# A change to a kernel

A Trainium2 kernel in raw Bass. Each change is traced through the code before it is run; then its result is given, and at the end why.

## The inputs

The reference program's inputs, by name, type and shape:

~~~text
L0_attn_x: float32 [4, 512, 128]
L0_attn_W_q: float32 [128, 128]
L0_attn_b_q: float32 [128]
L0_attn_W_k: float32 [128, 128]
L0_attn_b_k: float32 [128]
L0_attn_W_v: float32 [128, 128]
L0_attn_b_v: float32 [128]
L0_attn_W_o: float32 [128, 128]
L0_attn_b_o: float32 [128]
L0_ffn_ln1_g: float32 [128]
L0_ffn_ln1_b: float32 [128]
L0_ffn_ln2_g: float32 [128]
L0_ffn_ln2_b: float32 [128]
L0_ffn_wq: float32 [128, 128]
L0_ffn_bq: float32 [128]
L0_ffn_wk: float32 [128, 128]
L0_ffn_bk: float32 [128]
L0_ffn_wv: float32 [128, 128]
L0_ffn_bv: float32 [128]
L0_ffn_wo: float32 [128, 128]
L0_ffn_bo: float32 [128]
L0_ffn_gate_w: float32 [128, 8]
L0_ffn_gate_b: float32 [8]
L0_ffn_w1: float32 [8, 128, 512]
L0_ffn_b1: float32 [8, 512]
L0_ffn_w2: float32 [8, 512, 128]
L0_ffn_b2: float32 [8, 128]
L1_attn_w_in: float32 [384, 128]
L1_attn_b_in: float32 [384]
L1_attn_w_out: float32 [128, 128]
L1_attn_b_out: float32 [128]
L1_ffn_wi_w: float32 [512, 128]
L1_ffn_wo_w: float32 [128, 512]
L1_ffn_lora_As: float32 [8, 16, 128]
L1_ffn_lora_Bs: float32 [8, 512, 16]
L1_ffn_top_k_indices: int32 [2]
L1_ffn_top_k_values: float32 [2]
~~~

## The kernel

This version passes the check below. Parts that the changes do not touch are left out, as marked.

~~~python
from contextlib import ExitStack
import concourse.bass as bass
from concourse import mybir
F32 = mybir.dt.float32
BF16 = mybir.dt.bfloat16
I32 = mybir.dt.int32
U32 = mybir.dt.uint32
ALU = mybir.AluOpType
ACT = mybir.ActivationFunctionType
AX = mybir.AxisListType.X
P = 128
NB, S = 4, 512
TB = S // P
H, DH = 16, 8
HALF = P // 2
E, F = 8, 512
FB = F // P
TOPK = 2
RANK = 16
EPS = 1e-5
SCALE = float(1.0 / DH ** 0.5)
# ... lines 22 to 29 left out
NQK = 3
VW = DH + DH + 2
VROW = H * VW + 32 - VW
TILES = 2 * TB
SLOTS = TILES + E - 1
ROW = P + 1
# ... lines 36 to 43 stand in the diff
    True: [[(i, i * P, i * P, (i + 1) * P) for i in range(TB)],
# ... lines 45 to 60 left out
NEVER = 3e38
# ... lines 62 to 69 stand in the diff
NEXT = [("stats", 0, 0.0), ("rstd", 0, 0.0), ("norm", 0, 0.35), ("hT", 0, 0.5), ("q", 0, 0.65), ("qrem", 0, 0.7),
        ("k", 0, 0.8), ("krem", 0, 0.85), ("qmid", 0, 0.9), ("kmid", 0, 1.0), ("qlo", 0, 1.0), ("klo", 0, 1.05),
# ... lines 72 to 74 left out
STACK = [(0, 0), (0, 1), (0, 2), (1, 0), (1, 3), (1, 5), (0, 3), (0, 4), (1, 1), (1, 4), (0, 5), (1, 2)]
# ... lines 76 to 82 stand in the diff
ROUTE_ALONE = [("pick", 1.1), ("rank", 1.4), ("place", 1.45), ("place", 1.65), ("place", 1.85)], 1.7, 0.005
TILE = 0.207
UNIT = 0.26
def tiles_of(hm, at):
    jobs = []
    for t in range(SLOTS):
        up = at + TILE * t
# ... lines 90 to 104 left out
def segment(batches, causal_of, jobs):
# ... lines 106 to 130 left out
        to = min(end + LEAD, len(quads))
# ... lines 132 to 153 left out
    at = len(quads)
    while due or jobs:
# ... lines 156 to 158 left out
        slot += 1
# ... lines 160 to 172 stand in the diff
        for b in range(NB):
            jobs += norms(4 * m + b, end - 10.9 + 4 * b, BESIDE if b < NB - 1 else ALONE)
        jobs += routing(2 * m, end - 6.9, ROUTE_BESIDE) + routing(2 * m + 1, end + 1.1, ROUTE_ALONE)
        jobs += [(end - 0.8, "xload", 2 * m, None), (end + 4.0, "xload", 2 * m + 1, None)]
        jobs += tiles_of(2 * m, end + 0.75) + tiles_of(2 * m + 1, end + 4.5)
        jobs += [(end + 4.05, "yload", 4 * m + b, None) for b in range(2)] + \
            [(end + 7.75, "yload", 4 * m + b, None) for b in (2, 3)]
        jobs += [(end + 4.45, "yadd", 4 * m, None), (end + 4.55, "yadd", 4 * m + 1, None)]
        if m == 0:
            jobs += beginning(4, end + 4.6)
        else:
            jobs += [(end + 8.1, "yadd", 6, None), (end + 8.15, "yadd", 7, None)]
            for b, at in enumerate((4.5, 5.4, 8.1, 9.25)):
                jobs += norms(8 + b, end + at - 0.05, ALONE)
                jobs += dense(8 + b, end + 7.75 + 4 * UNIT * b)
            jobs += beginning(12, end + 9.0)
        plan += segment(batches, causal_of, jobs)
    end, jobs = 16, []
    for b, at in enumerate((5.5, 9.5, 14.9, 17.5)):
        jobs += norms(12 + b, at, BESIDE if b < NB - 1 else ALONE)
        jobs += dense(12 + b, (14.2, 15.4, 16.9, 18.4)[b])
        jobs += [((14.2, 15.4, 16.9, 18.4)[b] + 5 * UNIT, "send", b, None)]
    return plan + segment([12, 13, 14, 15], causal_of, jobs)
def program(nc, d):
    with ExitStack() as ctx:
        def sb(name, shape, dt=F32):
            return ctx.enter_context(nc.sbuf_tensor(name, shape, dt))
        def sem(name):
            return ctx.enter_context(nc.semaphore(name))
# ... lines 202 to 207 left out
        res = sb("res", [P, NRES, TB, ROW])
# ... lines 209 to 213 left out
        hTa = sb("hTa", [P, 2, S])
        minus_half = sb("minus_half", [P, TB])
        hT = sb("hT", [P, S])
# ... lines 217 to 234 left out
        on = sb("on", [P, TB, P])
        onT = sb("onT", [P, S])
        upd = sb("upd", [P, TB, P])
        upd2 = onT[:, :].rearrange("p (i c) -> p i c", i=TB)
        stage = sb("stage", [P, 6 * S])
        identf = sb("identf", [P, P])
        identb = sb("identb", [P, P], BF16)
        mask_q = sb("mask_q", [P, 2, 2, P], BF16)
        mask_k = sb("mask_k", [P, 2, 2, P], BF16)
# ... lines 244 to 260 stand in the diff
        pref = sb("pref", [P, TILES, E])
        score = sb("score", [P, TILES, E])
# ... lines 263 to 270 left out
        more = sb("more", [P, E, TILES])
        ntile = sb("ntile", [P, E])
        first = sb("first", [P, E])
# ... lines 274 to 281 left out
        pad_number = sb("pad_number", [P, SLOTS], U32)
# ... lines 283 to 289 stand in the diff
        YALL_AT = XS_AT + SLOTS * ROW
# ... lines 291 to 295 left out
        mid_e = stage[:, 4 * S:6 * S].rearrange("p (a b c) -> p a b c", a=2, c=P)
# ... lines 297 to 312 stand in the diff
        const_first = sem("const_first")
        const_done = sem("const_done")
# ... lines 315 to 322 stand in the diff
        x_folded = sem("x_folded")
# ... lines 324 to 328 left out
        a_full = sem("a_full")
        a_free = sem("a_free")
        b_full = sem("b_full")
        b_free = sem("b_free")
# ... lines 333 to 355 left out
        y_loaded = [sem(f"y_loaded{b}") for b in range(NB)]
# ... lines 357 to 415 stand in the diff
                at_a[ev] = ordinal["a"]
# ... lines 417 to 438 left out
        def need(eng, s, n):
            key = (eng.engine, s.name)
            if n > known.get(key, 0):
                eng.wait_ge(s, n)
                known[key] = n
        block = ctx.enter_context(nc.Block())
        def pair_of(k):
            return ps[:, 2 * (k % 2):2 * (k % 2) + 2, :]
        def a_tiles(k):
            return ps[:, 2 * (k % 2), :].rearrange("p (i c) -> p i c", c=P)
        def b_bank(o):
            return ps[:, first_b + o % nbanks_b, :]
        def b_tiles(o):
            return b_bank(o).rearrange("p (i c) -> p i c", c=P)
# ... lines 453 to 464 left out
        def need_x(eng, l):
            if 8 <= l < 12:
                need(eng, x_moe, 4 + l % NB + 1)
            else:
# ... lines 469 to 474 stand in the diff
            return divmod(number_of(hm, t) - back, SLOTS) if number_of(hm, t) >= back else None
        def last_batch(hm):
# ... lines 477 to 495 left out
        def pe_program(pe):
            for ev in plan:
                name, n, at = ev
                w = batch[n]["w"] if name in ATTENTION else None
                if name in A_JOBS:
                    ka = at_a[ev]
# ... lines 502 to 505 left out
                if name == "hT":
                    need(pe, at_norm, n + 1)
                    for i in range(TB):
                        ins = pe.transpose(b_tiles(o)[:, i, :], lnx[:, i, :], identf[:, :])
# ... lines 510 to 519 stand in the diff
                elif name == "p1":
# ... lines 521 to 572 left out
                elif name == "out":
                    need(pe, b_free, at_b[("onT", n, None)] + 1)
                    for i in range(TB):
                        ins = pe.matmul(a_tiles(ka)[:, i, :], onT[:, i * P:(i + 1) * P], w["wo"], start=True, stop=True)
                    ins.then_inc(a_full, 1)
                elif name == "lT":
                    pe.wait_ge(ln_norm, n + 1)
                    for i in range(TB):
                        ins = pe.transpose(b_tiles(o)[:, i, :], rows_of(n)[:, i, :], identf[:, :])
# ... lines 582 to 590 stand in the diff
                    pe.wait_ge(picked, n + 1)
# ... lines 592 to 616 left out
                elif name in ("fu0", "fu1"):
                    kx = int(name[2])
                    need(pe, a_free, at_a[("flip", FLIPS - 1, None)] + 1)
                    need(pe, b_free, at_b[("lT", n, None)] + 1)
                    pe.matmul(pair_of(ka)[:, 0, :] if kx else b_bank(o), wk[:, kx, at * P:(at + 1) * P], hTa[:, n % 2, :],
                              start=True, stop=True).then_inc(a_full if kx else b_full, 1)
                elif name == "fdn":
                    for k_ in range(FB):
                        pe.wait_ge(mid_done, FB * (n - 8) + k_ + 1)
                        for i in range(TB):
# ... lines 627 to 654 stand in the diff
                if name in ATTENTION:
                    N = batch[n]
                    w = N["w"]
                if name in B_JOBS:
                    o = at_b[ev]
                    need(a, b_full, o + 1)
# ... lines 661 to 673 stand in the diff
                                 scale=scale).then_inc(b_free, 1)
                elif name in ("qmid", "kmid"):
                    c_ = 0 if name == "qmid" else 1
                    need(a, rem_done[c_], n + 1)
                    a.activation(parts[:, c_, 1, :], q32[:, c_, :], ACT.Copy).then_inc(mid_cast[c_], 1)
# ... lines 679 to 681 left out
                elif name == "p2":
# ... lines 683 to 688 left out
                    for s in range(2):
                        need(a, b_full, o + s + 1)
                        a.activation(pt[:, k_ % NPT, S * s:S * s + width], b_bank(o + s)[:, 0:width],
                                     ACT.Exp).then_inc(b_free, 1)
                elif name == "evac":
                    need(a, pv_done, at_pv[final_pv(n, 2 * at + 1)] + 1)
                    if at_evac[(n, at)]:
# ... lines 696 to 702 stand in the diff
                        need(a, a_full, at_a[("out", n - 1, None)] + 1)
                        need(a, guard_done, 2 * N["guards"])
                    a.activation(onT[:, :], b_bank(o), ACT.Copy).then_inc(b_free, 1)
                elif name == "lT":
# ... lines 707 to 713 stand in the diff
                        a.activation(hTa[:, n % 2, :], b_bank(o), ACT.Copy).then_inc(b_free, 1)
                elif name == "tt":
                    if tile_before(n, at, 2):
                        need(a, b_full, at_b[("up", *tile_before(n, at, 2))] + 1)
                    a.activation(hTm[:, number_of(n, at) % 2, :], b_bank(o)[:, 0:P], ACT.Identity, bias=gcol[:, 3:4],
                                 scale=gcol[:, 2:3]).then_inc(b_free, 1)
                elif name == "up":
# ... lines 721 to 726 left out
                    ins.then_inc(b_free, 1)
                elif name == "fu0":
                    need(a, a_free, at_a[("dn", 2, SLOTS - 1)] + 1)
                    need(a, mid_done, FB * (n - 8) + at - 1)
                    a.activation(relu[:, at % 2, :], b_bank(o), ACT.Relu).then_inc(b_free, 1)
                elif name == "pads":
# ... lines 733 to 745 stand in the diff
            return eng.memset(va[i][:, :, :], 0.0)
        def one_value(eng, i, odd):
            pairs = va[i][:, :, 0:VW * H].rearrange("p k (o s c) -> p k o s c", o=2, c=VW)
            return eng.memset(pairs[:, :, odd, :, DH + 9 * odd:DH + 9 * odd + 1], 1.0)
# ... lines 750 to 753 left out
        def dve_program(v):
# ... lines 755 to 765 left out
            for ev in plan:
                name, n, at = ev
                if name in ATTENTION:
                    N = batch[n]
                    w = N["w"]
                if name in A_JOBS:
                    ka = at_a[ev]
                    need(v, a_full, ka + 1)
                if name == "stats":
# ... lines 775 to 788 left out
                        v.bn_stats(a_stats[:, j, :], tile(x, N["b"], j)).then_inc(at_stat, 1)
# ... lines 790 to 795 stand in the diff
                        need(v, b_full, at_b[("hT", n - 1, None)] + 1)
                    r_ = a_rstd2[:, :] if w["moe"] else a_rstd[:, n % NB, :]
                    for j in range(TB):
# ... lines 799 to 810 stand in the diff
                    zeros_between(v, 1).then_inc(cleared, 1)
                    ones_below(v, 1).then_inc(cleared, 1)
                elif name == "v":
# ... lines 814 to 819 stand in the diff
                        half = VW * H // 2
                        dst = va[n % 2][:, :, half * odd:half * (odd + 1)].rearrange("p k (s c) -> p k s c", c=VW)
                        for u in range(2):
# ... lines 823 to 830 stand in the diff
                    g, c_, t = at
                    need(v, m_parts, 4 * (at_quad[(n, g)] - 1))
                    if w["causal"]:
                        width = max(col + k1 - k0 for _, col, k0, k1 in PASS1[True][c_])
                        v.tensor_reduce(blockm[:, g % 2, :, t, PLACES[c_]],
                                        pair_of(ka)[:, :, 0:width].rearrange("p s (b c) -> p s b c", c=P), AX, ALU.max,
                                        negate=True).then_inc(a_free, 1)
# ... lines 838 to 845 left out
                elif name == "o":
# ... lines 847 to 853 left out
                    for odd in range(2):
                        g = 2 * at + odd
                        ins = v.tensor_tensor(on[:, :, 32 * g:32 * g + 32].rearrange("p i (j e) -> p i j e", e=DH),
# ... lines 857 to 859 left out
                                              .broadcast_to([P, TB, 4, DH]), ALU.mult)
                    ins.then_inc(a_free, 1)
# ... lines 862 to 868 stand in the diff
                        v.tensor_scalar(upd2[:, :, :], upd[:, :, :], 0.0, None, ALU.max).then_inc(guard_done, 1)
                        v.wait_ge(guard_done, 2 * N["guards"] + 1)
                        v.scalar_tensor_tensor(upd[:, :, :], upd[:, :, :], 0.0, upd2[:, :, :], ALU.min,
                                               ALU.add).then_inc(guard_done, 1)
# ... lines 873 to 886 left out
                elif name == "lnorm":
# ... lines 888 to 892 left out
                    src = res[:, n % NRES, :, 0:P] if n < 8 else tiles(x, n % NB)
                    for j in range(TB):
                        ins = v.tensor_scalar(rows_of(n)[:, j, :], src[:, j, :], l_mv[:, n % 2, j, 0:1],
# ... lines 896 to 905 stand in the diff
                    need(v, const_done, NCONST)
# ... lines 907 to 937 left out
                elif name == "place":
                    need(v, placed, n + 1)
                    step(v.tensor_tensor(last_e[:, :], first[:, :], ntile[:, :], ALU.add))
                    v.tensor_tensor(owner_c[:, :, :], count[0:1, :].rearrange("p (t o) -> p t o", o=1)
                                    .broadcast_to([1, SLOTS, E - 1]),
                                    last_e[0:1, 0:E - 1].rearrange("p (o e) -> p o e", o=1)
                                    .broadcast_to([1, SLOTS, E - 1]), ALU.is_ge).then_inc(owner_step, 1)
                    v.wait_ge(owner_step, 3 * n + 1)
                    v.tensor_reduce(ownerf[:, :], owner_c[:, :, :], AX, ALU.add).then_inc(owner_step, 1)
                    v.wait_ge(owner_step, 3 * n + 2)
                    v.tensor_copy(owner[:, SLOTS * (n % 2):SLOTS * (n % 2 + 1)], ownerf[:, :]).then_inc(owner_step, 1)
# ... lines 949 to 955 stand in the diff
                    v.tensor_copy(we[:, number_of(n, at) % NWE, :], experts[:, bass.ds(next_expert[n], 1), :]
# ... lines 957 to 971 left out
                elif name == "fu1":
# ... lines 973 to 976 left out
                    v.tensor_scalar(mid[:, at, :], pair_of(ka)[:, 0, :], 0.0, tkv[:, 1:2], ALU.max,
                                    ALU.mult).then_inc(a_free, 1)
                    need(v, a_free, ka + 1)
                    need(v, b_free, at_b[("fu0", n, at)] + 1)
                    v.scalar_tensor_tensor(mid[:, at, :], relu[:, at % 2, :], tkv[:, 0:1], mid[:, at, :], ALU.mult,
                                           ALU.add).then_inc(mid_done, 1)
                elif name == "fdn":
# ... lines 984 to 1003 stand in the diff
# ... lines 1004 to 1062 left out
        def pool_program(g_):
            for ev in plan:
                name, n, at = ev
                if name in ATTENTION:
                    N = batch[n]
                    w = N["w"]
                if name == "rstd":
# ... lines 1070 to 1077 left out
                    if w["moe"]:
# ... lines 1079 to 1083 left out
                        g_.tensor_scalar(a_tmp[:, :], a_tmp[:, :], EPS, None, ALU.add).then_inc(at_rstd, 1)
# ... lines 1085 to 1087 left out
                        g_.tensor_tensor(a_rstd2[:, :], a_tmp[:, :], r_, ALU.mult).then_inc(at_rstd, 1)
                elif name == "keep":
# ... lines 1090 to 1096 stand in the diff
                            g_.tensor_scalar(res[:, i % NRES, j, 0:P], tile(x, N["b"], j), a_mv[:, n % NB, j, 0:1],
                                             a_rstd[:, n % NB, j:j + 1], ALU.subtract, ALU.mult).then_inc(h_kept, 1)
# ... lines 1099 to 1105 left out
                elif name == "split":
# ... lines 1107 to 1113 left out
                    src = negm[:, at % 2].rearrange("p s t i -> p s (t i)")
# ... lines 1115 to 1122 left out
                elif name == "out":
# ... lines 1124 to 1129 left out
                    dst = res[:, N["moes"] % NRES, :, 0:P] if w["moe"] else tiles(x, N["b"])
# ... lines 1131 to 1138 left out
                elif name == "scatter":
# ... lines 1140 to 1144 left out
                    g_.indirect_dma_start(d["sorted"][n], bass.IndirectOffsetOnAxis(pos[:, n % 2, at:at + 1], 0),
                                          res[:, i % NRES, at % TB, :], None).then_inc(rows_sorted[i % NB], 16)
                elif name == "ysend":
                    r = number_of(n, at) % NY
                    g_.wait_ge(a_free, at_a[("dn", n, at)] + 1)
                    g_.indirect_dma_start(d["y_rows"][n], bass.IndirectOffsetOnAxis(numbers_y[:, r:r + 1], 0),
                                          ysb[:, r, :], None).then_inc(y_sent[r], 16)
        def sync_program(sp):
# ... lines 1153 to 1162 stand in the diff
                    for s in range(2):
# ... lines 1164 to 1187 stand in the diff
                    elif n == 2:
# ... lines 1189 to 1191 left out
                    for b in (0, 1):
                        sp.wait_ge(rows_sorted[2 * (n % 2) + b], 16 * TB * (n // 2 + 1))
# ... lines 1194 to 1196 left out
                elif name == "yload":
                    hm, b = n // 2, n % NB
# ... lines 1199 to 1206 left out
        def stack(eng, n, at):
# ... lines 1208 to 1219 left out
            dst, src = (qs, ks)[c_][n % NQK], parts[:, c_, part, :]
            if p_ < NPROD - 1:
                eng.dma_start(dst[p_:P:DH, :, :], src).then_inc(qk_loaded, 16)
                return
            for s in range(2):
                eng.dma_start(dst[HALF * s + p_:HALF * s + p_ + DH * (DH - 1):DH, :, :],
                              src[HALF * s:HALF * (s + 1) - DH]).then_inc(qk_loaded, 16)
# ... lines 1227 to 1248 stand in the diff
            sp.wait_ge(m_loaded, len(at_m) * 32)
        @block.gpsimd
        def _(g_):
# ... lines 1252 to 1269 left out
        @block.vector
# ... lines 1271 to 1306 stand in the diff
    d["out"] = nc.dram_tensor("out_dram", shape, F32, kind="ExternalOutput").ap()
    program(nc, d)
    return run_bass_kernel_spmd(nc, [arrays], core_ids=[0]).results[0]["out_dram"]
~~~

## The check

Each version is built for the chip and then run in the instruction-level simulator with its race detector on. The run must end, and the outputs must be finite and agree with the reference within bounds. A version can fail by a data race, a semaphore race, a deadlock, NaN or inf, wrong values, a read of memory that it has not written, or a refusal by the build. The simulator fills memory that was never written with NaN and refuses most reads of bytes that still belong to an earlier tile. The race detector takes semaphore waits and drains, with what follows from them, as order. Queue order serves between TensorE's matmuls and transposes, except in the row-tile case below; on another engine it does not order a compute instruction's write after an earlier compute instruction's read, whatever the distance. It also counts as data races, when nothing orders them, two engines on one PSUM bank and 32-partition quadrant, reads included; two matmuls from different row tiles of one tiling mode into one bank and quadrant; and two Pool instructions in which different Q7 cores both read or both write the same 16 partitions, the cores being counted from each operand's start partition. A wait on an engine's compute instruction covers its earlier compute instructions. Most reads of SBUF or PSUM bytes last written under another tensor's name are refused, padding included.

## Change 1, to the kernel above

~~~diff
--- before.py
+++ after.py
@@ -36,8 +36,11 @@
 NRES = 3
 NWE = 3
 NY = 8
-FLIPS = 2 + 2 * TOPK
+FLIPS = TOPK
 WE = 2 * F + FB + P
+C_FIRST = 2 * P + 6 + 4
+C_NEXT = C_FIRST + 4 * P + 2 * E + TOPK
+C_ALL = C_NEXT + 12 * P
 TWO_ONES = 1.0019378662109375
 PASS1 = {
     False: [[(i, 0, 0, S)] for i in range(TB)],
@@ -62,8 +65,10 @@
 LEAD = 2.0
 PREP = [("stats", 7.6), ("rstd", 7.55), ("norm", 7.1), ("hT", 6.9), ("q", 6.7), ("qrem", 6.65), ("k", 6.5),
         ("krem", 6.45), ("qmid", 6.3), ("kmid", 6.1), ("qlo", 6.05), ("klo", 5.9), ("v", 3.0), ("keep", -3.0)]
-HEAD = [("stats", 0), ("rstd", 0), ("norm", 0), ("hT", 0), ("q", 0), ("qrem", 0), ("k", 0), ("krem", 0), ("qmid", 0),
-        ("kmid", 0), ("qlo", 0), ("klo", 0), ("clear", 0), ("v", 0), ("stats", 1), ("rstd", 1), ("norm", 1)]
+HEAD = [("stats", 0), ("rstd", 0), ("norm", 0), ("stats", 1), ("rstd", 1), ("clear", 0), ("hT", 0), ("q", 0), ("qrem", 0),
+        ("k", 0), ("krem", 0), ("qmid", 0), ("kmid", 0), ("qlo", 0), ("klo", 0), ("v", 0), ("norm", 1)]
+HEAD_STACK = [(0, 0), (0, 1), (0, 2), (1, 0), (1, 3), (1, 5), (0, 3), (0, 4), (1, 1), (1, 4), (0, 5), (1, 2)]
+ON_ACT = [(1, 5), (1, 1), (1, 4), (1, 2)]
 SECOND = [("hT", 1.4), ("q", 1.3), ("qrem", 1.25), ("k", 1.15), ("krem", 1.1), ("qmid", 1.0), ("kmid", 0.9), ("qlo", 0.85),
           ("klo", 0.8), ("v", -1.0), ("keep", -7.0)]
 SECOND_STACK, SECOND_EVERY = 1.2, 0.2
@@ -76,7 +81,7 @@
 STACK_FROM, STACK_EVERY = 6.4, 0.25
 M_LATER = 4
 V_LATER = 2
-LOADS_FIRST, LOADS_FROM, LOADS_EVERY = 8, 3.1, 0.25
+LOADS_FROM, LOADS_EVERY = 3.1, 0.5
 BESIDE = [("lstats", 0.35), ("lrstd", 0.35), ("xfold", 0.55), ("lnorm", 0.8), ("lT", 1.3), ("gate", 1.7)]
 ALONE = [("lstats", 0.15), ("lrstd", 0.15), ("xfold", 0.25), ("lnorm", 0.55), ("lT", 0.8), ("gate", 1.05)]
 ROUTE_BESIDE = [("pick", 2.0), ("rank", 2.5), ("place", 2.7), ("place", 2.9), ("place", 3.1)], 3.2, 0.15
@@ -160,13 +165,12 @@
         at += 1 / 8
     assert done1 == len(pass1)
     return out
-def schedule(causal_of, loads):
-    first = [(-100.0, name, k, None) for name, k in HEAD] + [(-50.0, "stack", 0, which) for which in STACK]
+def schedule(causal_of):
+    first = [(-100.0, name, k, None) for name, k in HEAD] + [(-50.0, "stack", 0, which) for which in HEAD_STACK]
     first += [(at, "setup", i, None) for i, at in enumerate(SETUPS)]
-    first += [(-200.0 if i < LOADS_FIRST else LOADS_FROM + (i - LOADS_FIRST) * LOADS_EVERY, "load", i, None)
-              for i in range(loads)]
-    first += [(-0.9, "wflip", 0, None), (2.9, "gates", 0, None), *[(4.0 + hm, "pads", hm, None) for hm in range(4)], (8.0, "late", 0, None), (8.6, "late", 1, None)]
-    first += [(14.2 + 0.15 * f, "flip", f, None) for f in range(FLIPS)] + [(15.2, "perm", 0, None)]
+    first += [(LOADS_FROM + e * LOADS_EVERY, "load", e, None) for e in range(E)]
+    first += [*[(4.0 + hm, "pads", hm, None) for hm in range(4)], (8.0, "late", 0, None), (8.6, "late", 1, None)]
+    first += [(14.2 + 0.3 * f, "flip", f, None) for f in range(FLIPS)]
     plan = []
     for m, (batches, end) in enumerate((([0, 1, 2, 3], 16), ([4, 5, 6, 7, 8, 9, 10, 11], 32))):
         jobs = first if m == 0 else [(-0.6, "yadd", 2, None), (-0.5, "yadd", 3, None)]
@@ -244,17 +248,13 @@
         eye = sb("eye", [P, TB, HALF], BF16)
         ones_col = sb("ones_col", [P, 1])
         zero_col = sb("zero_col", [P, 1])
-        wraw = sb("wraw", [P, 8, P])
-        wT = sb("wT", [P, 4, P])
-        wperm = sb("wperm", [P, 6, P])
-        bcol = sb("bcol", [P, 6])
+        wpk = sb("wpk", [P, C_ALL])
         bcols = sb("bcols", [P, 6])
-        bvb = sb("bvb", [P, 3, P])
-        bob = sb("bob", [P, 3, P])
-        gcol = sb("gcol", [P, 4])
+        bcol, gcol = wpk[:, 2 * P:2 * P + 6], wpk[:, 2 * P + 6:C_FIRST]
+        gw_at = C_FIRST + 4 * P
+        gw, gbb = wpk[:, gw_at:gw_at + E], wpk[:, gw_at + E:gw_at + 2 * E]
+        tkv = wpk[:, gw_at + 2 * E:C_NEXT]
         experts = sb("experts", [P, E, WE])
-        gw = sb("gw", [P, E])
-        gbb = sb("gbb", [P, E])
         logit = sb("logit", [P, TILES, E])
         lmax = sb("lmax", [P, TILES])
         pref_i = sb("pref_i", [P, TILES, E], I32)
@@ -283,7 +283,6 @@
         wk = sb("wk", [P, TOPK, F])
         wo2 = sb("wo2", [P, FB, P])
         idx = sb("idx", [1, TOPK], I32)
-        tkv = sb("tkv", [P, TOPK])
         ptf = pt[:, :, :].rearrange("p a c -> p (a c)")
         we = ptf[:, 0:NWE * WE].rearrange("p (a c) -> p a c", c=WE)
         XS_AT = NWE * WE
@@ -297,16 +296,13 @@
         hTm = sb("hTm", [P, 2, P])
         relu = stage[:, 0:2 * S].rearrange("p (a c) -> p a c", a=2)
         mid = stage[:, 2 * S:6 * S].rearrange("p (a c) -> p a c", a=FB)
-        wi_raw = stage[:, 0:F].rearrange("p (a c) -> p a c", c=P)
-        wo_raw = stage[:, F:2 * F]
-        loA = stage[0:RANK, 2 * F:2 * F + TOPK * P].rearrange("p (a c) -> p a c", a=TOPK)
-        loB = stage[:, 1280:1280 + TOPK * FB * RANK].rearrange("p (a b c) -> p a b c", a=TOPK, b=FB)
-        loBT = stage[0:RANK, 1408:1408 + TOPK * F].rearrange("p (a c) -> p a c", a=TOPK)
+        lo = stage[0:RANK, 0:TOPK * (P + F)].rearrange("p (a c) -> p a c", a=TOPK)
         wiT = stage[:, 2432:2432 + F]
-        w_in = res[:, :, :, :].rearrange("p a b c -> p (a b c)")[:, 0:4 * P].rearrange("p (a c) -> p a c", c=P)
         x_loaded = sem("x_loaded")
         w_loaded = sem("w_loaded")
+        w_next = sem("w_next")
         w_rest = sem("w_rest")
+        experts_loaded = sem("experts_loaded")
         ffn_loaded = sem("ffn_loaded")
         idx_loaded = sem("idx_loaded")
         lora_loaded = sem("lora_loaded")
@@ -315,8 +311,6 @@
         cleared = sem("cleared")
         x_rest = sem("x_rest")
         set_dve = sem("set_dve")
-        w_in_loaded = sem("w_in_loaded")
-        gates_loaded = sem("gates_loaded")
         ln_stat = sem("ln_stat")
         ln_rstd = sem("ln_rstd")
         ln_norm = sem("ln_norm")
@@ -357,59 +351,24 @@
         out_done = sem("out_done")
         SETUP_COUNTS = [3, 1, 1, 7, 4, 9]
         NCONST = sum(SETUP_COUNTS)
-        W = [
-            dict(wq=wperm[:, 0, :], wk=wperm[:, 1, :], wv=wraw[:, 2, :], wo=wraw[:, 3, :], n=0,
-                 g=gcol[:, 0:1], b=gcol[:, 1:2], causal=False, moe=True, nan_guard=False),
-            dict(wq=wperm[:, 2, :], wk=wperm[:, 3, :], wv=wraw[:, 6, :], wo=wraw[:, 7, :], n=1,
-                 g=ones_col[:, :], b=zero_col[:, :], causal=True, moe=False, nan_guard=False),
-            dict(wq=wperm[:, 4, :], wk=wperm[:, 5, :], wv=wT[:, 2, :], wo=wT[:, 3, :], n=2,
-                 g=ones_col[:, :], b=zero_col[:, :], causal=True, moe=False, nan_guard=True),
-        ]
+        def layer(n, at_q, at_v, **more):
+            c = [wpk[:, at:at + P] for at in (at_q, at_q + P, at_v, at_v + P, at_v + 2 * P, at_v + 3 * P)]
+            return dict(wq=c[0], wk=c[1], wv=c[2], wo=c[3], bv=c[4], bo=c[5], n=n, **more)
+        W = [layer(0, 0, C_FIRST, g=gcol[:, 0:1], b=gcol[:, 1:2], causal=False, moe=True, nan_guard=False)] + \
+            [layer(1 + j, C_NEXT + 6 * P * j, C_NEXT + 6 * P * j + 2 * P, g=ones_col[:, :], b=zero_col[:, :], causal=True,
+                   moe=False, nan_guard=bool(j)) for j in range(2)]
         batch = [dict(b=n % NB, w=W[w]) for n, w in enumerate([0] * 4 + [1] * 4 + [0] * 4 + [2] * 4)]
         for n, N in enumerate(batch):
             N["moes"] = sum(M["w"]["moe"] for M in batch[:n])
             N["guards"] = sum(M["w"]["nan_guard"] for M in batch[:n])
         causal_of = [N["w"]["causal"] for N in batch]
-        wl = []
-        w_in_loads = [(w_in[:, 0:3, :], d["L1_attn_w_in"].rearrange("(a p) d -> p a d", p=P)),
-                      (w_in[:, 3, :], d["L1_attn_w_out"])]
-        gates = [(gw[:, :], d["L0_ffn_gate_w"]), (gbb[:, :], d["L0_ffn_gate_b"].partition_broadcast(P))]
-        rest = [(experts[:, e, 0:F], d["L0_ffn_w1"][e]) for e in range(E)]
-        b_in = d["L1_attn_b_in"]
-        def weight(j, n):
-            return wraw[:, j, :], d[n]
-        def projection_bias(c_, v_):
-            o = v_.rearrange("(t s e) -> s e t", s=2, e=DH)
-            return [(bcol[64 * s:64 * s + 64, c_:c_ + 1], o[s]) for s in range(2)]
-        wl += [weight(0, "L0_ffn_wq")] + projection_bias(0, d["L0_ffn_bq"])
-        wl += [weight(1, "L0_ffn_wk")] + projection_bias(1, d["L0_ffn_bk"])
-        wl += [weight(2, "L0_ffn_wv"), weight(3, "L0_ffn_wo")]
-        for j, n in enumerate(("L0_attn_W_q", "L0_attn_W_k", "L0_attn_W_v", "L0_attn_W_o")):
-            rest.append(weight(4 + j, n))
-        for c_, v_ in enumerate((d["L0_attn_b_q"], d["L0_attn_b_k"], b_in[0:P], b_in[P:2 * P])):
-            rest += projection_bias(2 + c_, v_)
-        for j, v_ in enumerate((d["L0_ffn_bv"], d["L0_attn_b_v"], b_in[2 * P:3 * P])):
-            (rest if j else wl).append((bvb[:, j, :], v_.partition_broadcast(P)))
-        for j, v_ in enumerate((d["L0_ffn_bo"], d["L0_attn_b_o"], d["L1_attn_b_out"])):
-            (rest if j else wl).append((bob[:, j, :], v_.partition_broadcast(P)))
-        for j, n in enumerate(("L0_ffn_ln1_g", "L0_ffn_ln1_b", "L0_ffn_ln2_g", "L0_ffn_ln2_b")):
-            (gates if j > 1 else wl).append((gcol[:, j:j + 1], d[n].rearrange("(p o) -> p o", o=1)))
-        rest += [
-            *[(experts[:, e, F:2 * F].rearrange("p (a h) -> p a h", h=P),
-               d["L0_ffn_w2"][e].rearrange("(a p) h -> p a h", p=P)) for e in range(E)],
-            *[(experts[:, :, 2 * F + a:2 * F + a + 1],
-               d["L0_ffn_b1"][:, a * P:(a + 1) * P].rearrange("e (p o) -> p e o", o=1))
-              for a in range(FB)],
-            (experts[:, :, 2 * F + FB:WE], d["L0_ffn_b2"].partition_broadcast(P)),
-            (tkv[:, :], d["L1_ffn_top_k_values"].partition_broadcast(P)),
-        ]
         at_a, at_b, at_step, at_pv, at_m, at_evac, at_quad, pv_of_step = {}, {}, {}, {}, {}, {}, {}, {}
         ordinal = dict(a=0, b=0)
         ATTENTION = ("stats", "rstd", "norm", "keep", "hT", "q", "k", "v", "qrem", "krem", "qmid", "kmid", "qlo", "klo",
                      "clear", "stack", "p1", "split", "m", "p2", "pv", "evac", "o", "onT", "out")
         A_JOBS = ("p1", "v", "o", "out", "gate", "rank", "dn", "fu1", "fdn", "flip")
-        B_JOBS = ("p2", "hT", "q", "k", "m", "onT", "lT", "tt", "up", "fu0", "wflip")
-        plan = schedule(causal_of, len(rest))
+        B_JOBS = ("p2", "hT", "q", "k", "m", "onT", "lT", "tt", "up", "fu0")
+        plan = schedule(causal_of)
         for ev in plan:
             name = ev[0]
             if name in A_JOBS:
@@ -469,6 +428,8 @@
                 need(eng, x_attn, attention_of(l) + 1)
         def last_use(l):
             return ("gate", l, None) if l < 8 else ("fu1", l, FB - 1)
+        def need_layer(eng, n):
+            need(eng, w_rest if n >= 4 else w_next, 16)
         def number_of(hm, t):
             return hm * SLOTS + t
         def tile_before(hm, t, back):
@@ -510,10 +471,12 @@
                     ins.then_inc(b_full, 1)
                 elif name in ("q", "k"):
                     need(pe, b_free, at_b[("hT", n, None)] + 1)
-                    need(pe, set_dve, 10 if n >= 4 else 0)
+                    need(pe, w_loaded, 16)
+                    need(pe, w_rest, 16 if n >= 4 else 0)
                     pe.matmul(b_bank(o), w["w" + name], hT[:, :], start=True, stop=True).then_inc(b_full, 1)
                 elif name == "v":
                     need(pe, b_free, at_b[("hT", n, None)] + 1)
+                    need_layer(pe, n)
                     for i in range(TB):
                         ins = pe.matmul(a_tiles(ka)[:, i, :], hT[:, i * P:(i + 1) * P], w["wv"], start=True, stop=True)
                     ins.then_inc(a_full, 1)
@@ -582,9 +545,8 @@
                     ins.then_inc(b_full, 1)
                 elif name == "gate":
                     need(pe, b_free, at_b[("lT", n, None)] + 1)
-                    need(pe, gates_loaded, 16 * len(gates))
                     for i in range(TB):
-                        ins = pe.matmul(pair_of(ka)[:, 0, i * E:(i + 1) * E], hTa[:, n % 2, i * P:(i + 1) * P], gw[:, :],
+                        ins = pe.matmul(pair_of(ka)[:, 0, i * E:(i + 1) * E], hTa[:, n % 2, i * P:(i + 1) * P], gw,
                                         start=True, stop=True)
                     ins.then_inc(a_full, 1)
                 elif name == "rank":
@@ -627,28 +589,10 @@
                             ins = pe.matmul(a_tiles(ka)[:, i, :], mid[:, k_, i * P:(i + 1) * P], wo2[:, k_, :],
                                             start=(k_ == 0 and i == 0), stop=(k_ == FB - 1), skip_group_check=True)
                     ins.then_inc(a_full, 1)
-                elif name == "wflip":
-                    pe.wait_ge(w_in_loaded, 32)
-                    for i in range(4):
-                        ins = pe.transpose(b_tiles(o)[:, i, :], w_in[:, i, :], identf[:, :])
-                    ins.then_inc(b_full, 1)
                 elif name == "flip":
-                    pe.wait_ge(ffn_loaded, 32)
-                    if n < 2:
-                        for i in range(FB):
-                            ins = pe.transpose(a_tiles(ka)[:, i, :], (wi_raw[:, i, :], wo_raw[:, i * P:(i + 1) * P])[n],
-                                               identf[:, :])
-                        ins.then_inc(a_full, 1)
-                    elif n < 2 + TOPK:
-                        need(pe, lora_loaded, 32 * TOPK)
-                        for i in range(FB):
-                            ins = pe.transpose(a_tiles(ka)[0:RANK, i, :], loB[:, n - 2, i, :], identf[:, :])
-                        ins.then_inc(a_full, 1)
-                    else:
-                        kx = n - 2 - TOPK
-                        need(pe, a_free, at_a[("flip", 2 + kx, None)] + 1)
-                        pe.matmul(pair_of(ka)[:, 0, :], loA[:, kx, :], loBT[:, kx, :], start=True,
-                                  stop=True).then_inc(a_full, 1)
+                    need(pe, lora_loaded, 16 * (n + 1))
+                    pe.matmul(pair_of(ka)[:, 0, :], lo[:, n, 0:P], lo[:, n, P:P + F], start=True,
+                              stop=True).then_inc(a_full, 1)
         def act_program(a):
             for ev in plan:
                 name, n, at = ev
@@ -661,13 +605,14 @@
                 if name == "hT":
                     if n:
                         need(a, a_full, at_a[("v", n - 1, None)] + 1)
+                    need(a, w_loaded, 16)
                     a.activation(hT[:, :], b_bank(o), ACT.Identity, bias=w["b"], scale=w["g"]).then_inc(b_free, 1)
                 elif name in ("q", "k"):
                     c_ = 0 if name == "q" else 1
                     col = 2 * w["n"] + c_
                     scale = SCALE if name == "q" else 1.0
                     need(a, lo_done[c_], n)
-                    need(a, set_dve, 10 if n >= 4 else 0)
+                    need(a, set_dve, 2)
                     a.activation(q32[:, c_, :], b_bank(o), ACT.Identity, bias=bcols[:, col:col + 1], scale=scale)
                     need(a, qk_loaded, n * STACKED)
                     a.activation(parts[:, c_, 0, :], b_bank(o), ACT.Identity, bias=bcols[:, col:col + 1],
@@ -696,7 +641,7 @@
                         need(a, a_full, at_a[round_before(n, at)] + 1)
                     a.activation(ot[:, :], pv_bank, ACT.Copy).then_inc(pv_free, 1)
                 elif name == "stack":
-                    if at[0] == 1 and n == 0:
+                    if n == 0 and at in ON_ACT:
                         stack(a, n, at)
                 elif name == "onT":
                     if n:
@@ -707,7 +652,6 @@
                     if n >= 2:
                         need(a, a_full, at_a[last_use(n - 2)] + 1)
                     if n < 8:
-                        need(a, gates_loaded, 16 * len(gates))
                         a.activation(hTa[:, n % 2, :], b_bank(o), ACT.Identity, bias=gcol[:, 3:4],
                                      scale=gcol[:, 2:3]).then_inc(b_free, 1)
                     else:
@@ -733,13 +677,10 @@
                     need(a, const_done, NCONST)
                     a.dma_start(d["sorted"][n].rearrange("(t p) c -> p t c", p=P), sorted_rows[0])\
                         .then_inc(prefilled, 16)
-                elif name == "wflip":
-                    a.activation(wT[:, :, :].rearrange("p a c -> p (a c)"), b_bank(o), ACT.Copy).then_inc(b_free, 1)
         def first_weights(v):
-            v.wait_ge(w_loaded, 16 * len(wl))
-            scale_biases(v, 0, 2)
-            for j in range(2):
-                stacking_order(v, j, wraw[:, j, :])
+            v.wait_ge(w_loaded, 16)
+            v.tensor_copy(bcols[:, 1:6:2], bcol[:, 1:6:2]).then_inc(set_dve, 1)
+            v.tensor_scalar(bcols[:, 0:6:2], bcol[:, 0:6:2], SCALE, None, ALU.mult).then_inc(set_dve, 1)
         def ones_below(eng, i):
             return eng.memset(ks[i][:, :, :].rearrange("p t c -> p (t c)").bitcast(F32), TWO_ONES)
         def empty_values(eng, i):
@@ -790,6 +731,12 @@
                     need(v, at_stat, 8 * n + 4)
                     for j in range(TB):
                         v.bn_aggr(a_mv[:, n % NB, j, :], a_stats[:, j, :]).then_inc(at_stat, 1)
+                    if n == 0:
+                        first_weights(v)
+                        empty_values(v, 0).then_inc(cleared, 1)
+                        v.wait_ge(cleared, 2)
+                        one_value(v, 0, 0).then_inc(cleared, 1)
+                        one_value(v, 0, 1).then_inc(cleared, 1)
                 elif name == "norm":
                     need(v, at_rstd, rstd_steps(n + 1))
                     if n:
@@ -799,12 +746,6 @@
                         ins = v.tensor_scalar(lnx[:, j, :], tile(x, N["b"], j), a_mv[:, n % NB, j, 0:1], r_[:, j:j + 1],
                                               ALU.subtract, ALU.mult)
                     ins.then_inc(at_norm, 1)
-                    if n == 0:
-                        first_weights(v)
-                        empty_values(v, 0).then_inc(cleared, 1)
-                        v.wait_ge(cleared, 2)
-                        one_value(v, 0, 0).then_inc(cleared, 1)
-                        one_value(v, 0, 1).then_inc(cleared, 1)
                 elif name in ("krem", "klo") and n in (0, 4, 12):
                     remainder(v, name, n)
                 elif name == "clear":
@@ -814,6 +755,7 @@
                     if n == 0:
                         v.wait_ge(cleared, CLEARED)
                     need(v, const_done, 3 if n else 0)
+                    need_layer(v, n)
                     if n >= 2:
                         need(v, pv_done, at_pv[final_pv(n - 2, 3)] + 1)
                     for odd in range(2):
@@ -823,8 +765,8 @@
                             c0 = 64 * u + 32 * odd
                             ins = v.tensor_tensor(dst[:, :, 4 * u:4 * u + 4, 9 * odd:9 * odd + DH],
                                                   a_tiles(ka)[:, :, c0:c0 + 32].rearrange("p i (j e) -> p i j e", e=DH),
-                                                  bvb[:, w["n"]:w["n"] + 1, c0:c0 + 32]
-                                                  .rearrange("p o (j e) -> p o j e", e=DH).broadcast_to([P, TB, 4, DH]),
+                                                  w["bv"][:, c0:c0 + 32]
+                                                  .rearrange("p (o j e) -> p o j e", o=1, e=DH).broadcast_to([P, TB, 4, DH]),
                                                   ALU.add)
                     ins.then_inc(a_free, 1)
                 elif name == "p1":
@@ -862,7 +804,7 @@
                 elif name == "out":
                     if n:
                         need(v, x_attn, n)
-                    bo = bob[:, w["n"]:w["n"] + 1, :].broadcast_to([P, TB, P])
+                    bo = w["bo"].rearrange("p (o c) -> p o c", o=1).broadcast_to([P, TB, P])
                     v.tensor_tensor(upd[:, :, :], a_tiles(ka), bo, ALU.add).then_inc(a_free, 1)
                     if w["nan_guard"]:
                         need(v, a_free, ka + 1)
@@ -896,10 +838,9 @@
                                               l_rstd[:, n % 2, j:j + 1], ALU.subtract, ALU.mult)
                     ins.then_inc(ln_norm, 1)
                 elif name == "gate":
-                    need(v, gates_loaded, 16 * len(gates))
                     half = slice(TB * (n % 2), TB * (n % 2) + TB)
                     v.tensor_tensor(logit[:, half, :], pair_of(ka)[:, 0, 0:TB * E].rearrange("p (i e) -> p i e", e=E),
-                                    gbb[:, :].rearrange("p (o e) -> p o e", o=1).broadcast_to([P, TB, E]),
+                                    gbb.rearrange("p (o e) -> p o e", o=1).broadcast_to([P, TB, E]),
                                     ALU.add).then_inc(a_free, 1)
                 elif name == "pick":
                     need(v, a_free, at_a[("gate", 2 * n + 1, None)] + 1)
@@ -949,7 +890,7 @@
                     v.wait_ge(owner_step, 3 * n + 3)
                     next_expert[n] = expert_of(v, n, 0)
                 elif name == "lay":
-                    need(v, w_rest, 16 * len(rest))
+                    need(v, experts_loaded, 16 * E)
                     need(v, pv_done, at_pv[final_pv(last_batch(n), 3)] + 1)
                     if tile_before(n, at, NWE):
                         need(v, a_free, at_a[("dn", *tile_before(n, at, NWE))] + 1)
@@ -984,20 +925,9 @@
                     v.scalar_tensor_tensor(tiles(x, n % NB), a_tiles(ka), 0.5, tiles(x, n % NB), ALU.mult,
                                            ALU.add).then_inc(a_free, 1)
                 elif name == "flip":
-                    if n < 2:
-                        v.tensor_copy((wiT, wo2[:, :, :].rearrange("p a c -> p (a c)"))[n],
-                                      pair_of(ka)[:, 0, :]).then_inc(a_free, 1)
-                    elif n < 2 + TOPK:
-                        v.tensor_copy(loBT[:, n - 2, :], pair_of(ka)[0:RANK, 0, :]).then_inc(a_free, 1)
-                    else:
-                        need(v, a_free, at_a[("flip", 0, None)] + 1)
-                        v.tensor_tensor(wk[:, n - 2 - TOPK, :], pair_of(ka)[:, 0, :], wiT, ALU.add).then_inc(a_free, 1)
-                elif name == "perm":
-                    need(v, w_rest, 16 * len(rest))
-                    need(v, b_free, at_b[("wflip", 0, None)] + 1)
-                    scale_biases(v, 2, 6)
-                    for j, src in enumerate((wraw[:, 4, :], wraw[:, 5, :], wT[:, 0, :], wT[:, 1, :])):
-                        stacking_order(v, 2 + j, src)
+                    if n == 0:
+                        need(v, ffn_loaded, 32)
+                    v.tensor_tensor(wk[:, n, :], pair_of(ka)[:, 0, :], wiT, ALU.add).then_inc(a_free, 1)
         def later_constants(g_, piece):
             done = [sum(SETUP_COUNTS[:piece])]
             def const(ins):
@@ -1090,7 +1020,6 @@
                     if w["moe"]:
                         i = N["moes"]
                         need(g_, at_rstd, rstd_steps(n + 1))
-                        need(g_, b_free, at_b[("wflip", 0, None)] + 1)
                         if i >= NRES:
                             need(g_, rows_sorted[(i - NRES) % NB], 16 * TB * ((i - NRES) // NB + 1))
                         for j in range(TB):
@@ -1153,10 +1082,9 @@
             for ev in plan:
                 name, n, at = ev
                 if name == "load":
-                    dst, src = rest[n]
-                    sp.dma_start(dst, src, allow_slow_non_contiguous=True).then_inc(w_rest, 16)
+                    sp.dma_start(experts[:, n, :], d["experts"][n]).then_inc(experts_loaded, 16)
                 elif name == "stack":
-                    if not (at[0] == 1 and n == 0):
+                    if not (n == 0 and at in ON_ACT):
                         stack(sp, n, at)
                 elif name == "m":
                     need(sp, b_free, at_b[ev] + 1)
@@ -1164,24 +1092,20 @@
                         r0 = HALF * s + ROWS
                         sp.dma_start(qs[n % NQK][r0:r0 + MROWS, 2 * at:2 * at + 2, :],
                                      mrow[24 * s:24 * s + 24, :]).then_inc(m_loaded, 16)
-                elif name == "gates":
-                    for dst, src in gates:
-                        sp.dma_start(dst, src, allow_slow_non_contiguous=True).then_inc(gates_loaded, 16)
                 elif name == "late":
                     if n == 0:
                         sp.dma_start(idx[:, :], d["L1_ffn_top_k_indices"].rearrange("(o k) -> o k", o=1))\
                             .then_inc(idx_loaded, 16)
                         sp.wait_ge(prefilled, 16 * 4)
-                        sp.dma_start(wi_raw, d["L1_ffn_wi_w"].rearrange("(a p) h -> p a h", p=P)).then_inc(ffn_loaded, 16)
-                        sp.dma_start(wo_raw, d["L1_ffn_wo_w"]).then_inc(ffn_loaded, 16)
+                        sp.dma_start(wiT, d["ffn"][:, 0:F]).then_inc(ffn_loaded, 16)
+                        sp.dma_start(wo2[:, :, :].rearrange("p a c -> p (a c)"), d["ffn"][:, F:2 * F])\
+                            .then_inc(ffn_loaded, 16)
                         continue
                     sp.wait_ge(idx_loaded, 16)
                     for kx in range(TOPK):
                         which = sp.value_load(idx[0:1, kx:kx + 1], min_val=0, max_val=E - 1)
-                        sp.dma_start(loA[:, kx, :], d["L1_ffn_lora_As"][bass.ds(which, 1), :, :]
-                                     .rearrange("o r h -> (o r) h")).then_inc(lora_loaded, 16)
-                        sp.dma_start(loB[:, kx, :, :], d["L1_ffn_lora_Bs"][bass.ds(which, 1), :, :]
-                                     .rearrange("o (a p) r -> p (o a) r", p=P)).then_inc(lora_loaded, 16)
+                        sp.dma_start(lo[:, kx, :], d["lora"][bass.ds(which, 1), :, :].rearrange("o r h -> (o r) h"))\
+                            .then_inc(lora_loaded, 16)
                 elif name == "xload":
                     if n == 0:
                         need(sp, a_free, at_a[("flip", FLIPS - 1, None)] + 1)
@@ -1227,22 +1151,14 @@
             for s in range(2):
                 eng.dma_start(dst[HALF * s + NPROD:HALF * s + NPROD + 1, :, :],
                               src[HALF * (s + 1) - DH:HALF * (s + 1)]).then_inc(qk_loaded, 16)
-        def scale_biases(v, c0, c1):
-            v.tensor_copy(bcols[:, c0 + 1:c1:2], bcol[:, c0 + 1:c1:2]).then_inc(set_dve, 1)
-            v.tensor_scalar(bcols[:, c0:c1:2], bcol[:, c0:c1:2], SCALE, None, ALU.mult).then_inc(set_dve, 1)
-        def stacking_order(v, j, src):
-            v.tensor_copy(wperm[:, j, :].rearrange("p (s e t) -> p s e t", s=2, e=DH),
-                          src.rearrange("p (t s e) -> p s e t", s=2, e=DH)).then_inc(set_dve, 1)
         out_t = d["out"].rearrange("b (i p) h -> b p i h", p=P)
         @block.sync
         def _(sp):
             x_tiles = d["L0_attn_x"].rearrange("b (i p) d -> p (b i) d", p=P)
             sp.dma_start(x[:, 0:TB, :], x_tiles[:, 0:TB, :]).then_inc(x_loaded, 16)
-            for dst, src in wl:
-                sp.dma_start(dst, src, allow_slow_non_contiguous=True).then_inc(w_loaded, 16)
+            sp.dma_start(wpk[:, C_FIRST:C_NEXT], d["weights"][:, C_FIRST:C_NEXT]).then_inc(w_next, 16)
             sp.dma_start(x[:, TB:TB * NB, :], x_tiles[:, TB:, :]).then_inc(x_rest, 16)
-            for dst, src in w_in_loads:
-                sp.dma_start(dst, src).then_inc(w_in_loaded, 16)
+            sp.dma_start(wpk[:, C_NEXT:C_ALL], d["weights"][:, C_NEXT:C_ALL]).then_inc(w_rest, 16)
             sync_program(sp)
             sp.wait_ge(out_done, 16 * NB)
             sp.wait_ge(qk_loaded, len(batch) * STACKED)
@@ -1271,36 +1187,57 @@
         def _(v):
             ones_below(v, 0).then_inc(cleared, 1)
             dve_program(v)
-        SET_DVE = 2 + 2
         @block.scalar
         def _(a):
+            a.dma_start(wpk[:, 0:C_FIRST], d["weights"][:, 0:C_FIRST]).then_inc(w_loaded, 16)
             a.wait_ge(const_first, NFIRST)
             a.activation(a_tmp[:, 0:1], zero_col[:, :], ACT.Exp).then_inc(table_loaded, 1)
-            a.wait_ge(w_loaded, 16 * len(wl))
-            a.wait_ge(set_dve, SET_DVE)
             act_program(a)
         @block.tensor
         def _(pe):
             pe.wait_ge(const_first, NFIRST)
-            pe.wait_ge(w_loaded, 16 * len(wl))
-            pe.wait_ge(set_dve, SET_DVE)
             pe_program(pe)
-NAMES = ["L0_attn_x", "L0_attn_W_q", "L0_attn_b_q", "L0_attn_W_k", "L0_attn_b_k", "L0_attn_W_v", "L0_attn_b_v",
-         "L0_attn_W_o", "L0_attn_b_o", "L0_ffn_ln1_g", "L0_ffn_ln1_b", "L0_ffn_ln2_g", "L0_ffn_ln2_b", "L0_ffn_wq",
-         "L0_ffn_bq", "L0_ffn_wk", "L0_ffn_bk", "L0_ffn_wv", "L0_ffn_bv", "L0_ffn_wo", "L0_ffn_bo", "L0_ffn_gate_w",
-         "L0_ffn_gate_b", "L0_ffn_w1", "L0_ffn_b1", "L0_ffn_w2", "L0_ffn_b2", "L1_attn_w_in", "L1_attn_b_in",
-         "L1_attn_w_out", "L1_attn_b_out", "L1_ffn_wi_w", "L1_ffn_wo_w", "L1_ffn_lora_As", "L1_ffn_lora_Bs",
-         "L1_ffn_top_k_indices", "L1_ffn_top_k_values"]
 def kernel(**inputs):
     import concourse.bacc as bacc
     import numpy as np
     from concourse.bass_utils import run_bass_kernel_spmd
+    a = {name: np.ascontiguousarray(value) for name, value in inputs.items()}
+    w_in, b_in = a["L1_attn_w_in"], a["L1_attn_b_in"]
+    def heads_first(t):
+        return t.reshape(*t.shape[:-1], H // 2, 2, DH).swapaxes(-3, -2).swapaxes(-2, -1).reshape(t.shape)
+    def everywhere(v):
+        return np.broadcast_to(v, (P, v.shape[-1]))
+    projections = [(a["L0_ffn_wq"], a["L0_ffn_wk"], a["L0_ffn_wv"], a["L0_ffn_wo"]),
+                   (a["L0_attn_W_q"], a["L0_attn_W_k"], a["L0_attn_W_v"], a["L0_attn_W_o"]),
+                   (w_in[0:P].T, w_in[P:2 * P].T, w_in[2 * P:3 * P].T, a["L1_attn_w_out"].T)]
+    biases = [(a["L0_ffn_bq"], a["L0_ffn_bk"], a["L0_ffn_bv"], a["L0_ffn_bo"]),
+              (a["L0_attn_b_q"], a["L0_attn_b_k"], a["L0_attn_b_v"], a["L0_attn_b_o"]),
+              (b_in[0:P], b_in[P:2 * P], b_in[2 * P:3 * P], a["L1_attn_b_out"])]
+    columns = [heads_first(projections[0][0]), heads_first(projections[0][1])]
+    columns += [heads_first(biases[j][c]).reshape(P, 1) for j in range(3) for c in range(2)]
+    columns += [a[f"L0_ffn_ln{i}_{c}"].reshape(P, 1) for i in (1, 2) for c in ("g", "b")]
+    columns += [projections[0][2], projections[0][3], everywhere(biases[0][2]), everywhere(biases[0][3]),
+                a["L0_ffn_gate_w"], everywhere(a["L0_ffn_gate_b"]), everywhere(a["L1_ffn_top_k_values"])]
+    for j in (1, 2):
+        columns += [heads_first(projections[j][0]), heads_first(projections[j][1]), projections[j][2],
+                    projections[j][3], everywhere(biases[j][2]), everywhere(biases[j][3])]
+    packed = {
+        "L0_attn_x": a["L0_attn_x"],
+        "weights": np.concatenate(columns, axis=1),
+        "experts": np.concatenate([a["L0_ffn_w1"], a["L0_ffn_w2"].reshape(E, FB, P, P).swapaxes(1, 2).reshape(E, P, F),
+                                   a["L0_ffn_b1"].reshape(E, FB, P).swapaxes(1, 2),
+                                   np.broadcast_to(a["L0_ffn_b2"].reshape(E, 1, P), (E, P, P))], axis=2),
+        "ffn": np.concatenate([a["L1_ffn_wi_w"].T,
+                               a["L1_ffn_wo_w"].T.reshape(FB, P, P).swapaxes(0, 1).reshape(P, F)], axis=1),
+        "lora": np.concatenate([a["L1_ffn_lora_As"], a["L1_ffn_lora_Bs"].swapaxes(1, 2)], axis=2),
+        "L1_ffn_top_k_indices": a["L1_ffn_top_k_indices"],
+    }
     nc = bacc.Bacc("TRN2", target_bir_lowering=False, num_devices=1)
     arrays, d = {}, {}
-    for name in NAMES:
-        a = np.ascontiguousarray(inputs[name])
-        arrays[f"in_{name}"] = a
-        d[name] = nc.dram_tensor(f"in_{name}", a.shape, mybir.dt.from_np(a.dtype), kind="ExternalInput").ap()
+    for name, value in packed.items():
+        value = np.ascontiguousarray(value)
+        arrays[f"in_{name}"] = value
+        d[name] = nc.dram_tensor(f"in_{name}", value.shape, mybir.dt.from_np(value.dtype), kind="ExternalInput").ap()
     shape = inputs["L0_attn_x"].shape
     for name, rows, cols in (("sorted", SLOTS * P, ROW), ("y_rows", (TILES + SLOTS) * P, P)):
         d[name] = [nc.dram_tensor(f"{name}{hm}", (rows, cols), F32, kind="Internal").ap() for hm in range(4)]
~~~

### Trace

1. Hunks in order.
- Constants: FLIPS goes from 6 to 2. C_FIRST = 256+10 = 266, C_NEXT = 266+512+16+2 = 796, C_ALL = 796+1536 = 2332.
- HEAD runs stats 1 and rstd 1 before hT 0. HEAD_STACK and ON_ACT divide the first stacking DMAs between SP and ACT.
- Schedule: eight expert loads, two flips, no wflip, gates or perm.
- SBUF: wpk replaces wraw, wT, wperm, bcol, bvb, bob, gcol, gw, gbb and tkv. `lo` takes stage[0:16, 0:1280], and wiT stays at stage 2432:2944.
- Semaphores: w_next and experts_loaded added, w_in_loaded and gates_loaded removed.
- PE, ACT and DVE: weight waits move into the jobs; flip becomes one matmul and one add. first_weights moves from norm 0 to stats 0.
- Pool: keep loses its wait on wflip.
- SP: packed loads; `late` issues wiT, wo2 and two lora DMAs.
- Host: packing in numpy.

2. Is there room? Removed floats per partition: 1024+512+768+6+384+384+4+8+8+2 = 3100. Added: 2332. The footprint shrinks.

3. Do the packed columns match the views? The first block is wq 0:128, wk 128:256, bcol 256:262, gcol 262:266. The next is wv 266:394, wo 394:522, bv 522:650, bo 650:778, gw 778:786, gbb 786:794, tkv 794:796. `layer(0, 0, C_FIRST)` produces exactly these starts. Layer 1 begins at 796 and layer 2 at 1564, six blocks of 128 each, ending at 2332. `heads_first` turns (t s e) into (s t e) and then (s e t), the order of the removed stacking_order. Values hold.

4. Do the other packed arrays match? Expert rows hold w1 (512), w2 as (p a h) (512), b1 as 4 columns and b2 as 128, in all 1156 = WE. The ffn array holds wi transposed, then wo transposed and blocked as [p, a, h], which replaces the two PE transposes. A lora row is 128+512 = 640 columns on 16 partitions, two of them making 1280. The flip matmul has K=16, M=128, N=512: one PSUM bank, with both operands starting at partition 0. Legal.

5. Who waits for the wpk bytes?
- PE q and k: `need(pe, w_loaded, 16)`, with w_rest from n=4. PE v: need_layer, before out 0 and gate 0, so wo and gw are covered by w_next.
- ACT hT: w_loaded, which also covers gcol in lT and tt. ACT bcols: set_dve 2, both increments, after DVE has waited for w_loaded.
- DVE v: need_layer, which covers bv, bo, gbb and tkv. For n from 8 to 11, layer 0 data was already waited for at n<4.
Each of these three semaphores carries a single DMA of 16, so no part of another transfer can fill the count.

6. Does the new HEAD overwrite a_rstd2 early? Norm 0 reads a_rstd2, and Pool's rstd 1 writes it. Norm 0 still precedes stats 1 in HEAD, so no order cycle appears. Pool's own wait lies in lines 1070 to 1077, left out. Nothing printed points to a fault.

7. Does moving first_weights upset `cleared`? DVE issues ones_below(0), then empty_values(0), waits for 2, then writes the one columns. The sequence is the old one, earlier in the queue. Any other increments to `cleared` before that wait would be in left-out lines and are not guessed at. The clear job still precedes v 0.

8. Do the stacking DMAs still total the same? ON_ACT picks four of the twelve for ACT, and the complement test sends eight to SP: `if n == 0 and at in ON_ACT` against `if not (n == 0 and at in ON_ACT)`. Each runs once, so STACKED is preserved. The source waits are inside stack(), partly left out; it already served SP for both q and k at n>0.

9. Is wiT safe with an earlier DMA write? The write follows `sp.wait_ge(prefilled, 16 * 4)`, which covers the padding DMAs. DVE flip 0 waits for ffn_loaded 32, the total of its two DMAs. wo2 is read by PE fdn after fu0's wait on flip 1's a_free, and DVE reached that increment only after ffn_loaded 32. SP's xload 0 waits for the last flip before the MoE data moves. That chain holds.

10. Removed waits: keep's wait protected w_in inside res, and w_in is gone. `lay` now waits for experts_loaded 128, which is all eight loads. These close.

11. The lora loads. SP runs, for kx = 0 and 1:
`sp.dma_start(lo[:, kx, :], ...).then_inc(lora_loaded, 16)`.
No wait on lora_loaded stands between them; value_load only reads idx. Both can be in flight, total 32. The PE waits with
`need(pe, lora_loaded, 16 * (n + 1))`,
so flip 0 waits for 16 and flip 1 for 32. The removed code waited for `32 * TOPK` = 64, all four transfers.

12. Can the 16 at flip 0 be met by something other than transfer 0? The Trainium skill, in "DMA: Bandwidth & Descriptors", says that a DMA's increments come separately from its engines and that two in-flight DMAs sharing one semaphore can fill an intermediate count between them. It also says one queue does not order their completion. Eight increments from each transfer would satisfy the wait while lo[:, 0, :] is incomplete. Flip 0 then reads lo[:, 0, 0:640].

13. Does any other wait force both complete before flip 0? Flip's printed code has only this wait. DVE's ffn_loaded wait concerns other DMAs and sits after the matmul. idx_loaded precedes both issues. The plan distance from 8.6 to 14.2 is time in the schedule, not an order. The wait for 32 at flip 1 is the full total and is sound, but comes after flip 0. The suspicion stands: an ambiguous wait, with the unordered read of lo as its consequence.

14. Weighing: packing, space and the w_loaded, w_next and w_rest waits trace clean. The fault is the partial count of lora_loaded with two transfers in flight. On a simulated schedule the data would probably have landed, so values would be right, but a detector of semaphore races should object to a wait that different increments can meet. The same flaw could be reported as a data race on lo. A semaphore race is forecast, with some chance that same-queue DMAs are treated as ordered.

Verdict before the run: it fails with a semaphore race (chance of passing: 24 in 100).

### Result

The version failed with a semaphore race.

~~~text
SemaphoreRace: PE (I-10339) waits for semaphore $107 lora_loaded >= 16, which can be met by SP (I-202) (incremented it to 16) and also by SP (I-216) (incremented it to 32): on hardware the wait may pass after either.
~~~

## Trying a fix

Steps 11 to 13 found it: the PE wait for lora_loaded >= 16 is flip 0's `16 * (n + 1)`, and SP's I-202 and I-216 are the two unordered lora DMAs. Flip 0 must wait for the full 32; no new semaphore is needed.

~~~diff
--- before.py
+++ after.py
@@ -591,5 +591,5 @@
                     ins.then_inc(a_full, 1)
                 elif name == "flip":
-                    need(pe, lora_loaded, 16 * (n + 1))
+                    need(pe, lora_loaded, 16 * TOPK)
                     pe.matmul(pair_of(ka)[:, 0, :], lo[:, n, 0:P], lo[:, n, P:P + F], start=True,
                               stop=True).then_inc(a_full, 1)
~~~

Only both DMAs together can bring lora_loaded to 32, so flip 0 reads a complete `lo`, and flip 1 needs no further wait because `need` remembers 32. SP issues both transfers without waiting for a flip, so no cycle appears. The printed waits on ffn_loaded and experts_loaded already use full totals. The remaining risk is a second fault hidden by this one, chiefly in left-out lines around a_rstd2 or `cleared` after the new head order. Chance of passing: 86 in 100.

The patched version passed the check.

The pass confirms that a PE wait for 32 removes the race on `lora_loaded`, and that no second fault hid behind it in this check; the patched version was not run on a chip. The patch cures the fault. It gives up the chance that flip 0's matmul, or PE work queued behind it, overlaps the second lora load, and it keeps the packing and the two-flip form. A semaphore for each lora load would keep that chance; that form was not run.

## Why change 1 failed

The rule is that with two DMAs in flight on one semaphore, only the full total shows that either has landed. It comes from "DMA: Bandwidth & Descriptors", where SDMA engines post their increments separately. Before the change, the flip code waited for `32 * TOPK` = 64, the full total of its four transfers, and that protected it.

A chip could be harmed too, since PE could read `lo[:, 0, :]` before it had fully landed; the page reports such stale reads on trn2. Wrong values in this kernel: not run.

The trace in hindsight. The forecast of a semaphore race was right, and steps 11 to 13 decided it. Recounted, these hold: 3100 floats removed against 2332 added, expert rows of 1156, lora rows of 640, and 64 in the old wait. Steps 6, 7 and 8 leaned on left-out lines: Pool's waits in `rstd`, any other increments of `cleared`, and the source waits in `stack`. The patched version keeps all three as they were, so its pass settles those doubts for the check. The trace named no second fault, only a data race on `lo` as another report of the same flaw.

To carry over. When transfers that share one semaphore are regrouped and a wait for the full total becomes a wait per transfer, check whether each later DMA is ordered after that wait, or after the increments that the wait counts. If it is ordered after neither, the wait must count its increments too, or the transfers need separate semaphores.
